# A change to a kernel

A Trainium2 kernel in raw Bass. Each change is traced through the code before it is run; then its result is given, and at the end why.

## The inputs

From the reference program:

~~~python
kernel_name = 'mk_adaln_d1_jaxref_r8_a8bb87'
~~~

The reference program's inputs, by name, type and shape:

~~~text
L0_attn_hidden_states: float32 [8, 512, 128]
L0_attn_in_proj_w: float32 [512, 128]
L0_attn_conv_w: float32 [256, 1, 4]
L0_attn_conv_b: float32 [256]
L0_attn_x_proj_w: float32 [40, 256]
L0_attn_dt_w: float32 [256, 8]
L0_attn_dt_b: float32 [256]
L0_attn_A_log: float32 [256, 16]
L0_attn_D: float32 [256]
L0_attn_out_proj_w: float32 [128, 256]
L0_ffn_router_w: float32 [128, 8]
L0_ffn_router_b: float32 [8]
L0_ffn_sw1: float32 [128, 256]
L0_ffn_sb1: float32 [256]
L0_ffn_sw2: float32 [256, 128]
L0_ffn_sb2: float32 [128]
L0_ffn_rw1: float32 [8, 128, 256]
L0_ffn_rb1: float32 [8, 256]
L0_ffn_rw2: float32 [8, 256, 128]
L0_ffn_rb2: float32 [8, 128]
L0_c: float32 [8, 128]
L0_wmod: float32 [128, 768]
~~~

## The kernel

This version passes the check below. Parts that the changes do not touch are left out, as marked.

~~~python
from contextlib import ExitStack
import concourse.bass as bass
from concourse import mybir
F32 = mybir.dt.float32
F32R = mybir.dt.float32r
ALU = mybir.AluOpType
ACT = mybir.ActivationFunctionType
AX = mybir.AxisListType
B, L, DM = 8, 512, 128
DI = 2 * DM
NS = 16
R = 8
KC = 4
E, H = 8, 256
P = 128
NT = L // P
Q = DI // P
HQ = H // P
NG = 4
NC = NS // NG
CH = NC * Q
M_UP = (E + 1) * HQ
GROUPS = 2
EG = E // GROUPS
DOWNS = GROUPS * NT
H1_ROWS = EG * HQ + 3
EPS = 1e-5
GATE_MIN = 0.25
STATE_RING = 4
DECAY_RING = 4
BC_RING = 2
POOL_INPUT_CHUNKS = (1, 4, 6)
ROW_RB1, ROW_SB1, ROW_CONVB, ROW_DTB, ROW_D, ROWS = 0, 16, 18, 20, 22, 24
SA, CA, GA, SB, CB, GB = range(6)
class Batch:
    def __init__(self, index, parity):
        self.i = index
        self.p = parity
def adaln_mamba_moe_kernel(nc, x, in_proj_w, conv_w, conv_b, x_proj_w, dt_w, dt_b, a_log, d_skip,
                           out_proj_w, router_w, router_b, sw1, sb1, sw2, sb2, rw1, rb1, rw2, rb2,
                           cond, wmod, out):
    bc_dram = nc.dram_tensor("bc_rows", [B, 2 * NS, L], F32).ap()
    gate_dram = nc.dram_tensor("gate_rows", [B, 2 * DM], F32).ap()
    with ExitStack() as ctx:
        def sb(name, shape, dtype=F32):
            return ctx.enter_context(nc.sbuf_tensor(name, shape, dtype))
        def sem(name):
            return ctx.enter_context(nc.semaphore(name))
        ident = sb("ident", [P, P])
        conv_in_wT = sb("conv_in_wT", [P, Q, KC, P])
        z_wT = sb("z_wT", [P, DI])
        xp_wT = sb("xp_wT", [P, Q, 2 * NS + R])
        small_w = sb("small_w", [P, Q * P])
        out_wT = sb("out_wT", [P, Q, DM])
        router_sb = sb("router_sb", [P, E])
        router_bias = sb("router_bias", [P, E])
        up_hi = sb("up_hi", [P, E + 1, H], F32R)
        up_lo = sb("up_lo", [P, E + 1, H], F32R)
        down_w = sb("down_w", [P, E + 1, HQ, DM])
        vec = sb("vec", [P, ROWS])
        a_neg = sb("a_neg", [P, Q, NS])
        modT = sb("modT", [P, 4, B])
        constants = sb("constants", [P, 2 * NT])
        minus_half, eps_tile = constants[:, 0:NT], constants[:, NT:2 * NT]
        before = sb("before", [P, E, E], mybir.dt.bfloat16)
        x_sb = sb("x_sb", [P, NT, DM])
        h_sb = sb("h_sb", [P, KC - 1 + L])
        du = sb("du", [P, 2, Q, L])
        skip = sb("skip", [P, Q, L])
        z_silu = sb("z_silu", [P, 2, NT, DI])
        rows = sb("rows", [P, L])
        delta = sb("delta", [P, 2, Q, L])
        decay = sb("decay", [P, DECAY_RING, NG, L])
        state = sb("state", [P, STATE_RING, NG, L])
        bc = sb("bc", [P, BC_RING, 2, NG, L])
        gT_mix = sb("gT_mix", [P, NT * DI])
        g_soft = sb("g_soft", [P, Q, L])
        x1 = sb("x1", [P, NT, DM])
        gates = sb("gates", [P, 2, DM])
        h2 = sb("h2", [P, L])
        h2_hi = sb("h2_hi", [P, L], F32R)
        h2_lo = sb("h2_lo", [P, L], F32R)
        h1 = sb("h1", [P, H1_ROWS, L])
        w9 = sb("w9", [P, NT, E + 1])
        out_sb = sb("out_sb", [P, NT, DM])
        table_scratch = sb("table_scratch", [P, 4])
        bn = sb("bn", [P, NT, 6])
        mean_var = sb("mean_var", [P, 2, NT, 2])
        rstd = sb("rstd", [P, 2, NT])
        router_stats = sb("router_stats", [P, 2 * NT + 1])
        rmax, rsum = router_stats[:, 0:NT], router_stats[:, NT:2 * NT]
        pace = router_stats[:, 2 * NT:2 * NT + 1]
        gT = gT_mix[:, :].rearrange("p (t c) -> p t c", t=NT)
        mix = gT_mix[:, :].rearrange("p (g e d) -> p g e d", g=2, e=EG)
        mix_second = h2[:, :].rearrange("p (t d) -> p t d", t=NT)
        gt_eq = gT_mix[:, 0:2 * NT * E * E].rearrange("p (g t e j) -> p g t e j", g=2, t=NT, e=E)
        lg, ex, pr, rank = (gT_mix[:, k * NT * E:(k + 1) * NT * E].rearrange("p (t e) -> p t e", t=NT)
                            for k in range(2 * E, 2 * E + 4))
        gated = gT_mix[:, 0:NT * DM].rearrange("p (t d) -> p t d", t=NT)
        xhat2 = out_sb
        bcdt = rows[0:2 * NS + R, :]
        w9T = rows[64:64 + E + 1, :]
        dt_wT = small_w[0:2 * NS + R, :].rearrange("p (q d) -> p q d", q=Q)
        down_bias = small_w[64:64 + E + 1, 0:DM]
        raw = state[:, :, :, :].rearrange("p r n t -> p (r n t)")
        in_raw = raw[:, 0:4 * DM].rearrange("p (j d) -> p j d", j=4)
        conv_raw = raw[:, 512:512 + Q * KC].rearrange("p (q k) -> p q k", q=Q)
        conv_in_raw = raw[:, 1024:2048].rearrange("p (q k d) -> p q k d", q=Q, k=KC)
        xp_raw = raw[0:2 * NS + R, 2048:2048 + DI]
        dt_raw = raw[:, 2560:2560 + Q * (2 * NS + R)].rearrange("p (q r) -> p q r", q=Q)
        out_raw = raw[:, 3072:3072 + DI]
        vec_raw = raw[0:ROWS, 3584:3584 + P]
        cond_raw = raw[0:B, 3712:3712 + DM]
        condT = raw[:, 3840:3840 + B]
        a_raw = raw[:, 3904:3904 + Q * NS].rearrange("p (q n) -> p q n", q=Q)
        gate_raw = raw[0:B, 4096:4096 + 2 * DM]
        gate_sign = raw[0:B, 4352:4352 + 2 * DM]
        gate_abs = raw[0:B, 4608:4608 + 2 * DM]
        wmod_sb = raw[:, 5120:5120 + 6 * DM]
        up_raw = raw[:, 5888:5888 + (E + 1) * H].rearrange("p (e h) -> p e h", e=E + 1)
        psum = ctx.enter_context(nc.psum_tensor("psum", [P, 8, 512], F32))
        Y = (psum[:, 0, :], psum[:, 1, :])
        WORK = (psum[:, 2, :], psum[:, 3, :])
        WIDE = psum[:, 4:6, :].rearrange("p a c -> p (a c)")
        OUTP = psum[:, 6, :]
        G_ROWS = psum[:, 6:8, :].rearrange("p a c -> p (a c)")
        MISC = psum[:, 7, :]
        MOD = psum[:, 6, 0:4 * B]
        GATES = psum[0:B, 6, 128:128 + 2 * DM]
        cond_in = sem("condition_in")
        vec_in = sem("vectors_in")
        taps_in = sem("convolution_in")
        proj_in = sem("projections_in")
        experts_in = sem("experts_in")
        x_in = sem("x_in")
        x1_in = sem("residual_and_gates_in")
        bc_stored = sem("bc_stored")
        b_in = [sem(f"b_in{i}") for i in range(BC_RING)]
        c_in = [sem(f"c_in{i}") for i in range(BC_RING)]
        gates_stored = sem("gates_stored")
        out_stored = sem("out_stored")
        const_made = sem("const_made")
        raw_ready = sem("conv_scaled")
        set_mm = sem("setup_matmul")
        set_ev = sem("setup_evacuated")
        cond_silu = sem("cond_silu")
        gate_steps = sem("gate_steps")
        a_exp = sem("a_exp")
        bn_done = sem("bn_done")
        stats_done = sem("stats_done")
        rstd_eps = sem("rstd_eps")
        rstd_done = sem("rstd_done")
        xhat_done = sem("xhat_done")
        xT_done = sem("xT_done")
        h_done = sem("h_done")
        conv_done = sem("conv_done")
        xb_done = sem("xb_done")
        z_done = sem("z_done")
        zs_done = sem("zs_done")
        xproj_done = sem("xproj_done")
        bcdt_done = sem("bcdt_done")
        dt_done = sem("dt_done")
        sp_abs = sem("softplus_abs")
        sp_relu = sem("softplus_relu")
        delta_step = sem("delta_steps")
        sp_exp = sem("softplus_exp")
        sp_ln = sem("softplus_ln")
        delta_done = sem("delta_done")
        skip_done = sem("skip_done")
        du_done = sem("du_done")
        decay_done = sem("decay_done")
        input_dve = sem("input_dve")
        input_pool = sem("input_pool")
        scan_done = sem("scan_done")
        read_done = sem("readout_done")
        yacc_done = sem("yacc_done")
        skip_acc = sem("skip_accumulated")
        gT_done = sem("gT_done")
        g_tr = sem("g_transposed")
        g_done = sem("g_done")
        oproj_done = sem("oproj_done")
        gated_done = sem("gated_done")
        x1_done = sem("x1_done")
        bn2_done = sem("bn2_done")
        stats2_done = sem("stats2_done")
        rstd2_eps = sem("rstd2_eps")
        rstd2_done = sem("rstd2_done")
        xhat2_done = sem("xhat2_done")
        x1T_done = sem("x1T_done")
        h2_done = sem("h2_done")
        h2_high = sem("h2_high")
        h2_split = sem("h2_split")
        up_high = sem("up_high")
        up_split = sem("up_split")
        router_mm = sem("router_matmul")
        lg_step = sem("router_logits_steps")
        router_exp = sem("router_exp")
        prob_step = sem("router_prob_steps")
        w9_done = sem("weights_done")
        w9T_mm = sem("weights_transposed")
        w9T_done = sem("weightsT_done")
        up_done = sem("up_done")
        gelu_done = sem("gelu_done")
        down_done = sem("down_done")
        shared_done = sem("shared_done")
        mixmul_done = sem("mixmul_done")
        mixsum_done = sem("mixsum_done")
        fin_step = sem("final_steps")
        out_done = sem("out_done")
        silu_table = sem("silu_table_loaded")
        exp_table = sem("exp_table_loaded")
        gelu_table = sem("gelu_table_loaded")
        block = ctx.enter_context(nc.Block())
        def chunks_after(b, c):
            return b.i * CH + (c + 1)
        pool_inputs = len(POOL_INPUT_CHUNKS)
        dve_inputs = CH - pool_inputs
        def inputs_after(b, c):
            if c in POOL_INPUT_CHUNKS:
                return input_pool, b.i * pool_inputs + POOL_INPUT_CHUNKS.index(c) + 1
            return input_dve, b.i * dve_inputs + len([k for k in range(c + 1)
                                                      if k not in POOL_INPUT_CHUNKS])
        CONSTS = 8
        EXPERT_LOADS = 8 * 16
        MM_COND, MM_VEC, MM_MOD, MM_TAPS, MM_PROJ = range(1, 6)
        EV_MOD, EV_TAPS, EV_PROJ = range(1, 4)
        UP_ROUND = (WIDE[:, 0:L], WIDE[:, L:2 * L], WORK[0], WORK[1])
        UP_REST = (WORK[0], WORK[1], OUTP)
        UP_WIDE = H1_ROWS - 1
        def up_bank(m):
            return UP_ROUND[m % 4] if m < UP_WIDE else UP_REST[(m - UP_WIDE) % 3]
        def up_before(m):
            return max([k for k in range(m) if up_bank(k) is up_bank(m)], default=None)
        def pipeline(eng, slots, setup=None):
            slots(None, None, None, Batch(0, 0))
            if setup:
                setup()
            slots(None, None, Batch(0, 0), Batch(1, 1))
            slots(Batch(0, 0), None, Batch(1, 1), Batch(2, 0))
            slots(Batch(1, 1), Batch(0, 0), Batch(2, 0), Batch(3, 1))
            with eng.Fori(2, B - 3, 2) as i:
                slots(Batch(i, 0), Batch(i - 1, 1), Batch(i + 1, 1), Batch(i + 2, 0))
                slots(Batch(i + 1, 1), Batch(i, 0), Batch(i + 2, 0), Batch(i + 3, 1))
            slots(Batch(B - 2, 0), Batch(B - 3, 1), Batch(B - 1, 1), None)
            slots(Batch(B - 1, 1), Batch(B - 2, 0), None, None)
            slots(None, Batch(B - 1, 1), None, None)
        @block.sync
        def _(sp):
            first = [
                (taps_in, in_raw, in_proj_w.rearrange("(j p) d -> p j d", p=P)),
                (taps_in, conv_raw, conv_w.rearrange("(q p) o k -> p q (o k)", p=P)),
                (proj_in, xp_raw[0:2 * NS, :], x_proj_w[R:R + 2 * NS, :]),
                (proj_in, xp_raw[2 * NS:2 * NS + R, :], x_proj_w[0:R, :]),
                (proj_in, out_raw, out_proj_w),
            ]
            experts = [
                (router_sb[:, :], router_w),
                (router_bias[:, :], router_b.partition_broadcast(P)),
                (up_raw[:, 0:E, :], rw1.rearrange("e d h -> d e h")),
                (up_raw[:, E, :], sw1),
                (down_w[:, 0:E, :, :], rw2.rearrange("e (q p) d -> p e q d", p=P)),
                (down_w[:, E, :, :], sw2.rearrange("(q p) d -> p q d", p=P)),
                (down_bias[0:E, :], rb2),
                (down_bias[E:E + 1, :], sb2.rearrange("(a d) -> a d", a=1)),
            ]
            sp.dma_start(x_sb[:, :, :], x[0].rearrange("(t p) d -> p t d", p=P)).then_inc(x_in, 16)
            for arrived, dst, src in first:
                sp.dma_start(dst, src).then_inc(arrived, 16)
            sp.wait_ge(const_made, CONSTS)
            sp.dma_start(dt_raw[:, :, 2 * NS:2 * NS + R],
                         dt_w.rearrange("(q p) r -> p q r", p=P)).then_inc(proj_in, 16)
            for dst, src in experts:
                sp.dma_start(dst, src).then_inc(experts_in, 16)
            sp.wait_ge(gate_steps, 4)
            sp.dma_start(gate_dram, gate_raw).then_inc(gates_stored, 16)
            sp.wait_ge(gates_stored, 16)
            def load_bc(b, pair):
                slot = pair % BC_RING
                for which, arrived in enumerate((b_in[slot], c_in[slot])):
                    if not (isinstance(b.i, int) and b.i * NC + pair < BC_RING):
                        sp.wait_ge(read_done if which else scan_done,
                                   chunks_after(b, Q * (pair - BC_RING) + Q - 1))
                    src = bc_dram[b.i, which * NS + pair * NG:which * NS + (pair + 1) * NG, :]
                    sp.dma_start(bc[:, slot, which, :, :].rearrange("p n t -> p (n t)"),
                                 src.rearrange("n t -> (n t)").partition_broadcast(P)
                                 ).then_inc(arrived, 16)
            def slots(b, a, n, m):
                if m and not (isinstance(m.i, int) and m.i == 0):
                    sp.wait_ge(xT_done, m.i)
                    sp.dma_start(x_sb[:, :, :],
                                 x[m.i].rearrange("(t p) d -> p t d", p=P)).then_inc(x_in, 16)
                if b:
                    load_bc(b, 2)
                if n:
                    sp.wait_ge(bcdt_done, n.i + 1)
                    sp.dma_start(bc_dram[n.i], bcdt[0:2 * NS, :]).then_inc(bc_stored, 16)
                if b:
                    load_bc(b, 3)
                if n:
                    sp.wait_ge(bc_stored, n.i * 16 + 16)
                    load_bc(n, 0)
                    load_bc(n, 1)
                if a:
                    sp.wait_ge(out_done, a.i + 1)
                    sp.dma_start(out[a.i].rearrange("(t p) d -> p t d", p=P),
                                 out_sb[:, :, :]).then_inc(out_stored, 16)
                if b:
                    sp.dma_start(x1[:, :, :],
                                 x[b.i].rearrange("(t p) d -> p t d", p=P)).then_inc(x1_in, 16)
                    sp.dma_start(gates[:, :, :].rearrange("p g d -> p (g d)"),
                                 gate_dram[b.i].partition_broadcast(P)).then_inc(x1_in, 16)
            pipeline(sp, slots)
            sp.wait_ge(out_stored, 16 * B)
        @block.gpsimd
        def _(pool):
            pool.memset(ident[:, :], 0.0).then_inc(const_made, 1)
            pool.memset(before[:, :, :], 1.0).then_inc(const_made, 1)
            pool.memset(minus_half, -0.5).then_inc(const_made, 1)
            pool.memset(eps_tile, EPS).then_inc(const_made, 1)
            pool.memset(dt_raw, 0.0).then_inc(const_made, 1)
            pool.memset(w9[:, :, :], 1.0).then_inc(const_made, 1)
            pool.wait_ge(const_made, 6)
            pool.affine_select(out=ident[:, :], in_=ident[:, :], pattern=[[-1, P]],
                               compare_op=ALU.not_equal, fill=1.0, base=0,
                               channel_multiplier=1).then_inc(const_made, 1)
            pool.affine_select(out=before[:, :, :], in_=before[:, :, :], pattern=[[1, E], [-1, E]],
                               compare_op=ALU.is_gt, fill=0.0, base=0,
                               channel_multiplier=0).then_inc(const_made, 1)
            def make_rstd(which, stats, eps_added, done, b):
                pool.wait_ge(stats, b.i + 1)
                pool.tensor_tensor(rstd[:, which, :], mean_var[:, which, :, 1], eps_tile,
                                   ALU.add).then_inc(eps_added, 1)
                pool.wait_ge(eps_added, b.i + 1)
                pool.tensor_tensor(rstd[:, which, :], rstd[:, which, :], minus_half,
                                   ALU.pow).then_inc(done, 1)
            def scan_input(b, c):
                if c in POOL_INPUT_CHUNKS:
                    pair, q = c // Q, c % Q
                    if c == POOL_INPUT_CHUNKS[0]:
                        pool.wait_ge(du_done, b.i + 1)
                    pool.wait_ge(b_in[pair % BC_RING], b.i * 32 + 16 * (pair // BC_RING + 1))
                    if not (isinstance(b.i, int) and b.i == 0 and c < STATE_RING):
                        pool.wait_ge(yacc_done, chunks_after(b, c - STATE_RING))
                    pool.tensor_tensor(state[:, c % STATE_RING, :, :], bc[:, pair % BC_RING, 0, :, :],
                                       du[:, b.p, q:q + 1, :].broadcast_to([P, NG, L]),
                                       ALU.mult).then_inc(input_pool, 1)
            def readout(b, c):
                pair = c // Q
                pool.wait_ge(scan_done, chunks_after(b, c))
                pool.wait_ge(c_in[pair % BC_RING], b.i * 32 + 16 * (pair // BC_RING + 1))
                pool.tensor_tensor(state[:, c % STATE_RING, :, :], state[:, c % STATE_RING, :, :],
                                   bc[:, pair % BC_RING, 1, :, :], ALU.mult).then_inc(read_done, 1)
            def delta_x(n):
                pool.wait_ge(delta_done, Q * n.i + Q)
                pool.wait_ge(xproj_done, n.i + 1)
                pool.wait_ge(skip_done, Q * n.i + Q)
                pool.tensor_tensor(du[:, n.p, :, :], du[:, n.p, :, :], delta[:, n.p, :, :],
                                   ALU.mult).then_inc(du_done, 1)
            def slots(b, a, n, m):
                for c in range(CH):
                    if b:
                        if c == 0:
                            scan_input(b, 0)
                        if c + 1 < CH:
                            scan_input(b, c + 1)
                        readout(b, c)
                    if a and c == 0:
                        make_rstd(1, stats2_done, rstd2_eps, rstd2_done, a)
                    if m and c == 3:
                        make_rstd(0, stats_done, rstd_eps, rstd_done, m)
                    if n and c == 6:
                        delta_x(n)
            pipeline(pool, slots)
        @block.tensor
        def _(pe):
            pe.wait_ge(const_made, CONSTS)
            pe.wait_ge(cond_in, 32)
            nc.tensor.transpose(psum[:, 2, 0:B], cond_raw, ident[0:B, 0:B]).then_inc(set_mm, 1)
            pe.wait_ge(vec_in, 6 * 16)
# ... lines 380 to 401 left out
                    nc.tensor.transpose(psum[:, 0, cols], in_raw[:, Q + q, :], ident[:, :])
                    nc.tensor.transpose(psum[:, 0, DI + q * P:DI + (q + 1) * P], out_raw[:, cols],
                                        ident[:, :])
                    nc.tensor.transpose(psum[0:2 * NS + R, 1, cols], dt_raw[:, q, :], ident[:, :])
                    last = nc.tensor.transpose(psum[:, 1, DI + q * 64:DI + q * 64 + 2 * NS + R],
                                               xp_raw[:, cols], ident[0:2 * NS + R, 0:2 * NS + R])
                last.then_inc(set_mm, 1)
            def y_start(b):
                if not (isinstance(b.i, int) and b.i == 0):
                    pe.wait_ge(gT_done, b.i)
                pe.wait_ge(skip_done, Q * b.i + Q)
                for q in range(Q):
                    for t in range(NT):
                        last = nc.tensor.matmul(Y[q][:, t * P:(t + 1) * P],
                                                skip[:, q, t * P:(t + 1) * P], ident[:, :],
                                                start=(t == 0), stop=False, is_transpose=True,
                                                skip_group_check=True)
                last.then_inc(skip_acc, 1)
            def y_add(b, c):
                q = c % Q
                pe.wait_ge(read_done, chunks_after(b, c))
                for s in range(NG):
                    for t in range(NT):
                        last = nc.tensor.matmul(Y[q][:, t * P:(t + 1) * P],
                                                state[:, c % STATE_RING, s, t * P:(t + 1) * P],
                                                ident[:, :], start=False,
                                                stop=(c >= CH - Q and s == NG - 1),
                                                is_transpose=True, skip_group_check=True)
                last.then_inc(yacc_done, 1)
            def x_transpose(m, n, a):
                pe.wait_ge(xhat_done, m.i + 1)
                if a:
                    pe.wait_ge(w9T_done, a.i + 1)
                elif n:
                    pe.wait_ge(bcdt_done, n.i + 1)
                for t in range(NT):
                    last = nc.tensor.transpose(MISC[:, t * P:(t + 1) * P], x_sb[:, t, :], ident[:, :])
                last.then_inc(xT_done, 1)
            def conv_in(n, q, taps=range(KC)):
                if q == 0:
                    if isinstance(n.i, int) and n.i == 0:
                        pe.wait_ge(set_ev, EV_TAPS)
                    pe.wait_ge(h_done, n.i + 1)
                    if not (isinstance(n.i, int) and n.i < 3):
                        pe.wait_ge(gelu_done, M_UP * (n.i - 2))
                    elif n.i > 0:
                        pe.wait_ge(sp_relu, Q * n.i)
                for k in taps:
                    last = nc.tensor.matmul(WORK[q], conv_in_wT[:, q, k, :], h_sb[:, k:k + L],
                                            start=(k == 0), stop=(k == KC - 1))
                if k == KC - 1:
                    last.then_inc(conv_done, 1)
            def z_proj(n, a, blocks):
                if blocks[0] > 0:
                    pass
                elif a and not (isinstance(a.i, int) and a.i == 0):
                    pe.wait_ge(mixmul_done, DOWNS * a.i)
                elif not (isinstance(n.i, int) and n.i == 0):
                    pe.wait_ge(zs_done, 2 * n.i)
                for t in blocks:
                    last = nc.tensor.matmul(WIDE[:, t * DI:(t + 1) * DI],
                                            h_sb[:, KC - 1 + t * P:KC - 1 + (t + 1) * P],
                                            z_wT[:, :], start=True, stop=True)
                last.then_inc(z_done, 1)
            def x_proj(n, a):
                if isinstance(n.i, int) and n.i == 0:
                    pe.wait_ge(set_ev, EV_PROJ)
                pe.wait_ge(xb_done, Q * n.i + Q)
                if a:
                    pe.wait_ge(g_done, a.i + 1)
                for q in range(Q):
                    last = nc.tensor.matmul(MISC[0:2 * NS + R, :], xp_wT[:, q, :], du[:, n.p, q, :],
                                            start=(q == 0), stop=(q == Q - 1))
                last.then_inc(xproj_done, 1)
            def dt_proj(n):
                pe.wait_ge(bcdt_done, n.i + 1)
                for q in range(Q):
                    nc.tensor.matmul(WORK[q], dt_wT[2 * NS:2 * NS + R, q, :],
                                     bcdt[2 * NS:2 * NS + R, :], start=True,
                                     stop=True).then_inc(dt_done, 1)
            def g_transpose(a, n):
                pe.wait_ge(gT_done, a.i + 1)
                if not (isinstance(a.i, int) and a.i == 0):
                    pe.wait_ge(fin_step, 3 * a.i - 2)
                if n:
                    pe.wait_ge(h_done, n.i + 1)
                else:
                    pe.wait_ge(w9T_done, a.i)
                for q in range(Q):
                    for t in range(NT):
                        last = nc.tensor.transpose(G_ROWS[:, q * L + t * P:q * L + (t + 1) * P],
                                                   gT[:, t, q * P:(q + 1) * P], ident[:, :])
                last.then_inc(g_tr, 1)
            def out_proj(a):
                pe.wait_ge(g_done, a.i + 1)
                for t in range(NT):
                    for q in range(Q):
                        last = nc.tensor.matmul(OUTP[:, t * DM:(t + 1) * DM],
                                                g_soft[:, q, t * P:(t + 1) * P], out_wT[:, q, :],
                                                start=(q == 0), stop=(q == Q - 1))
                last.then_inc(oproj_done, 1)
            def x1_transpose(a, n):
                pe.wait_ge(xhat2_done, a.i + 1)
                if n:
                    pe.wait_ge(bcdt_done, n.i + 1)
                for t in range(NT):
                    last = nc.tensor.transpose(MISC[:, t * P:(t + 1) * P], xhat2[:, t, :], ident[:, :])
                last.then_inc(x1T_done, 1)
            def router(a):
                if isinstance(a.i, int) and a.i == 0:
                    pe.wait_ge(experts_in, EXPERT_LOADS)
                pe.wait_ge(h2_done, a.i + 1)
                for t in range(NT):
                    last = nc.tensor.matmul(MISC[:, t * E:(t + 1) * E], h2[:, t * P:(t + 1) * P],
                                            router_sb[:, :], start=True, stop=True)
                last.then_inc(router_mm, 1)
            def up(a, n, m):
                if m == 0:
                    if isinstance(a.i, int) and a.i == 0:
                        pe.wait_ge(up_split, 1)
                    pe.wait_ge(h2_split, a.i + 1)
                    if n:
                        pe.wait_ge(zs_done, 2 * n.i + 2)
                    else:
                        pe.wait_ge(mixmul_done, DOWNS * a.i)
                before = up_before(m)
                if before is not None:
                    pe.wait_ge(gelu_done, M_UP * a.i + before + 1)
                elif up_bank(m) is OUTP:
                    pe.wait_ge(gated_done, a.i + 1)
                elif m >= 2:
                    if n:
                        pe.wait_ge(sp_relu, Q * n.i + m - 1)
                    else:
                        pe.wait_ge(gelu_done, M_UP * a.i)
                cols = slice((m % HQ) * P, (m % HQ + 1) * P)
                high, low = up_hi[:, m // HQ, cols], up_lo[:, m // HQ, cols]
                nc.tensor.matmul(up_bank(m), high, h2_hi[:, :], start=True, stop=False)
                nc.tensor.matmul(up_bank(m), high, h2_lo[:, :], start=False, stop=False)
                nc.tensor.matmul(up_bank(m), low, h2_hi[:, :], start=False,
                                 stop=True).then_inc(up_done, 1)
            def weights_transpose(a):
                pe.wait_ge(w9_done, a.i + 1)
                pe.wait_ge(lg_step, 3 * a.i + 1)
                for t in range(NT):
                    last = nc.tensor.transpose(MISC[0:E + 1, t * P:(t + 1) * P], w9[:, t, :],
                                               ident[:, :])
                last.then_inc(w9T_mm, 1)
            def down(a, group, t):
                ts = slice(t * P, (t + 1) * P)
                if group == 0 and t < 2:
                    pe.wait_ge(gelu_done, M_UP * a.i + UP_WIDE - 1 + t)
                else:
                    pe.wait_ge(mixmul_done, DOWNS * a.i + group * NT + t - 1)
                if group > 0 and t == 0:
                    pe.wait_ge(gelu_done, M_UP * a.i + M_UP - HQ)
                wide = UP_ROUND[t % 2]
                for e in range(EG):
                    for q in range(HQ):
                        m = (group * EG + e) * HQ + q
                        last = nc.tensor.matmul(wide[:, e * DM:(e + 1) * DM], h1[:, m % H1_ROWS, ts],
                                                down_w[:, group * EG + e, q, :],
                                                start=(q == 0), stop=(q == HQ - 1))
                last.then_inc(down_done, 1)
            def shared_down(a, t):
                ts = slice(t * P, (t + 1) * P)
                if t == 0:
                    pe.wait_ge(gelu_done, M_UP * a.i + M_UP)
                    pe.wait_ge(w9T_done, a.i + 1)
                for q in range(HQ):
                    nc.tensor.matmul(OUTP[:, ts], h1[:, (E * HQ + q) % H1_ROWS, ts],
                                     down_w[:, E, q, :], start=(q == 0), stop=False)
                nc.tensor.matmul(OUTP[:, ts], w9T[:, ts], down_bias[:, :], start=False,
                                 stop=True).then_inc(shared_done, 1)
            def slots(b, a, n, m):
                if a:
                    y_add(a, CH - 1)
                if n:
                    conv_in(n, 0)
                if a:
                    g_transpose(a, n)
                if b:
                    y_start(b)
                if n:
                    conv_in(n, 1, range(1))
                if a:
                    out_proj(a)
                if n:
                    conv_in(n, 1, range(1, KC))
                if b:
                    y_add(b, 0)
                if n:
                    x_proj(n, a)
                    z_proj(n, a, range(NT // 2))
                if a:
                    x1_transpose(a, n)
                if n:
                    z_proj(n, a, range(NT // 2, NT))
                    dt_proj(n)
                for k in range(H1_ROWS):
                    if a:
                        up(a, n, k)
                    if a and k == 1:
                        router(a)
                    if b and k in (3, 8):
                        y_add(b, 1 + k // 8)
                for t in range(NT):
                    if a:
                        down(a, 0, t)
                    if b and t in (1, 3):
                        y_add(b, 3 + t // 2)
                    if a and t == 1:
                        weights_transpose(a)
                for k in range(H1_ROWS, M_UP):
                    if a:
                        up(a, n, k)
                if b:
                    y_add(b, 5)
                for t in range(NT):
                    if a:
                        down(a, 1, t)
                        shared_down(a, t)
                    if m and t == 1:
                        x_transpose(m, n, a)
                    if b and t == 2:
                        y_add(b, 6)
            pipeline(pe, slots, setup)
        @block.scalar
        def _(act):
            loads = [
                (cond_in, cond_raw, cond),
                (cond_in, wmod_sb, wmod),
                (vec_in, vec_raw[ROW_RB1:ROW_SB1, :], rb1.rearrange("e (q p) -> (e q) p", p=P)),
                (vec_in, vec_raw[ROW_SB1:ROW_CONVB, :], sb1.rearrange("(q p) -> q p", p=P)),
                (vec_in, vec_raw[ROW_CONVB:ROW_DTB, :], conv_b.rearrange("(q p) -> q p", p=P)),
                (vec_in, vec_raw[ROW_DTB:ROW_D, :], dt_b.rearrange("(q p) -> q p", p=P)),
                (vec_in, vec_raw[ROW_D:ROWS, :], d_skip.rearrange("(q p) -> q p", p=P)),
                (vec_in, a_raw, a_log.rearrange("(q p) n -> p q n", p=P)),
            ]
            for arrived, dst, src in loads:
                act.dma_start(dst, src).then_inc(arrived, 16)
            act.wait_ge(set_mm, MM_COND)
            nc.scalar.activation(condT, psum[:, 2, 0:B], ACT.Silu).then_inc(cond_silu, 1)
            def setup():
                act.wait_ge(vec_in, 6 * 16)
                nc.scalar.activation(a_neg[:, :, :], a_raw, ACT.Exp).then_inc(a_exp, 1)
            def load_silu_table(before):
                if not (isinstance(before, int) and before == 0):
                    act.wait_ge(silu_table, before)
                nc.scalar.activation(table_scratch[:, 0:1], eps_tile[:, 0:1],
                                     ACT.Silu).then_inc(silu_table, 1)
            def load_gelu_table(a):
                if not (isinstance(a.i, int) and a.i == 0):
                    act.wait_ge(gelu_table, a.i)
                nc.scalar.activation(table_scratch[:, 2:3], eps_tile[:, 0:1],
                                     ACT.Gelu).then_inc(gelu_table, 1)
            def load_exp_table(before):
                if not (isinstance(before, int) and before == 0):
                    act.wait_ge(exp_table, before)
                nc.scalar.activation(table_scratch[:, 1:2], eps_tile[:, 0:1],
                                     ACT.Exp).then_inc(exp_table, 1)
            def decays(b, c):
                pair, q = c // Q, c % Q
                r = c % DECAY_RING
                if c == 0:
                    act.wait_ge(delta_done, Q * b.i + Q)
                if not (isinstance(b.i, int) and b.i == 0 and c < DECAY_RING):
                    act.wait_ge(scan_done, chunks_after(b, c - DECAY_RING))
                for s in range(NG):
                    k = pair * NG + s
                    last = nc.scalar.activation(decay[:, r, s, 1:L], delta[:, b.p, q, 1:L], ACT.Exp,
                                                scale=a_neg[:, q, k:k + 1])
                last.then_inc(decay_done, 1)
            def h_rows(n):
                act.wait_ge(xT_done, n.i + 1)
                if not (isinstance(n.i, int) and n.i == 0):
                    act.wait_ge(z_done, 2 * n.i)
                else:
                    act.wait_ge(set_ev, EV_MOD)
                nc.scalar.activation(h_sb[:, KC - 1:KC - 1 + L], MISC, ACT.Identity,
                                     scale=modT[:, 1, bass.ds(n.i, 1)],
                                     bias=modT[:, 0, bass.ds(n.i, 1)]).then_inc(h_done, 1)
            def x_silu(n, q):
                if q == 0 and not (isinstance(n.i, int) and n.i < 2):
                    act.wait_ge(scan_done, (n.i - 1) * CH)
                act.wait_ge(conv_done, Q * n.i + q + 1)
                nc.scalar.activation(du[:, n.p, q, :], WORK[q], ACT.Silu,
                                     bias=vec[:, ROW_CONVB + q:ROW_CONVB + q + 1]
                                     ).then_inc(xb_done, 1)
            def skip_term(n):
                act.wait_ge(delta_done, Q * n.i + Q)
                for q in range(Q):
                    act.wait_ge(xb_done, Q * n.i + q + 1)
                    nc.scalar.activation(skip[:, q, :], du[:, n.p, q, :], ACT.Identity,
                                         scale=vec[:, ROW_D + q:ROW_D + q + 1]).then_inc(skip_done, 1)
            def z_gate(n):
                act.wait_ge(z_done, 2 * n.i + 2)
                if not (isinstance(n.i, int) and n.i < 2):
                    act.wait_ge(gT_done, n.i - 1)
                zs = z_silu[:, n.p, :, :].rearrange("p t c -> p (t c)")
                for j in range(2):
                    nc.scalar.activation(zs[:, j * 512:(j + 1) * 512], WIDE[:, j * 512:(j + 1) * 512],
                                         ACT.Silu).then_inc(zs_done, 1)
            def bcdt_rows(n):
                act.wait_ge(xproj_done, n.i + 1)
                if not (isinstance(n.i, int) and n.i == 0):
                    act.wait_ge(bc_stored, n.i * 16)
                    act.wait_ge(dt_done, Q * n.i)
                nc.scalar.activation(bcdt[:, :], MISC[0:2 * NS + R, :], ACT.Copy).then_inc(bcdt_done, 1)
            def softplus_parts(n, a):
                if a:
                    act.wait_ge(oproj_done, a.i + 1)
                if isinstance(n.i, int) and n.i == 0:
                    nc.scalar.activation(table_scratch[:, 3:4], eps_tile[:, 0:1], ACT.Exp)
                for q in range(Q):
                    bias = vec[:, ROW_DTB + q:ROW_DTB + q + 1]
                    act.wait_ge(dt_done, Q * n.i + q + 1)
                    nc.scalar.activation(g_soft[:, q, :], WORK[q], ACT.Abs,
                                         bias=bias).then_inc(sp_abs, 1)
                    nc.scalar.activation(delta[:, n.p, q, :], WORK[q], ACT.Relu,
                                         bias=bias).then_inc(sp_relu, 1)
            def softplus_log(n):
                act.wait_ge(sp_abs, Q * n.i + Q)
                nc.scalar.activation(g_soft[:, :, :], g_soft[:, :, :], ACT.Exp,
                                     scale=-1.0).then_inc(sp_exp, 1)
                act.wait_ge(sp_exp, n.i + 1)
                act.wait_ge(sp_relu, Q * n.i + Q)
                if not (isinstance(n.i, int) and n.i == 0):
                    act.wait_ge(skip_acc, n.i)
                nc.scalar.activation(skip[:, :, :], g_soft[:, :, :], ACT.Ln,
                                     bias=1.0).then_inc(sp_ln, 1)
            def g_rows(a, n):
                act.wait_ge(g_tr, a.i + 1)
                act.wait_ge(delta_done, Q * a.i + 2 * Q if n or isinstance(a.i, int) and a.i < B - 1
                            else Q * B)
                nc.scalar.activation(g_soft[:, :, :].rearrange("p q t -> p (q t)"), G_ROWS,
                                     ACT.Copy).then_inc(g_done, 1)
            def h2_rows(a):
                act.wait_ge(x1T_done, a.i + 1)
                if not (isinstance(a.i, int) and a.i == 0):
                    act.wait_ge(fin_step, 3 * a.i - 1)
                nc.scalar.activation(h2[:, :], MISC, ACT.Identity, scale=modT[:, 3, bass.ds(a.i, 1)],
                                     bias=modT[:, 2, bass.ds(a.i, 1)]).then_inc(h2_done, 1)
                nc.scalar.activation(h2_hi[:, :], MISC, ACT.Identity,
                                     scale=modT[:, 3, bass.ds(a.i, 1)],
                                     bias=modT[:, 2, bass.ds(a.i, 1)]).then_inc(h2_high, 1)
            def router_e(a):
                act.wait_ge(lg_step, 3 * a.i + 3)
                nc.scalar.activation(ex[:, :, :], lg[:, :, :], ACT.Exp).then_inc(router_exp, 1)
            def weights_out(a):
                act.wait_ge(w9T_mm, a.i + 1)
                if not (isinstance(a.i, int) and a.i == 0):
                    act.wait_ge(shared_done, NT * a.i)
                nc.scalar.activation(w9T[:, :], MISC[0:E + 1, :], ACT.Copy).then_inc(w9T_done, 1)
            def gelu(a, m):
                act.wait_ge(up_done, M_UP * a.i + m + 1)
                if m >= H1_ROWS:
                    act.wait_ge(down_done, DOWNS * a.i + NT)
                elif m == 0 and not (isinstance(a.i, int) and a.i == 0):
                    act.wait_ge(shared_done, NT * a.i)
                bias = ROW_RB1 + m
                nc.scalar.activation(h1[:, m % H1_ROWS, :], up_bank(m), ACT.Gelu,
                                     bias=vec[:, bias:bias + 1]).then_inc(gelu_done, 1)
            def slots(b, a, n, m):
                if n:
# ... lines 767 to 781 left out
                if a:
                    load_exp_table(a.i)
                    router_e(a)
                    for k in range(H1_ROWS):
                        gelu(a, k)
                if b:
# ... lines 788 to 795 left out
                if a:
                    load_gelu_table(a)
                    for k in range(H1_ROWS, M_UP):
                        gelu(a, k)
                if b and n:
# ... lines 801 to 812 left out
        def _(dve):
# ... lines 814 to 856 left out
            def stats(n):
                dve.wait_ge(x_in, 16 * n.i + 16)
                for t in range(NT):
                    last = nc.vector.bn_stats(bn[:, t, :], x_sb[:, t, :])
                last.then_inc(bn_done, 1)
                dve.wait_ge(bn_done, n.i + 1)
                nc.vector.memset(pace, 0.0)
                for t in range(NT):
                    last = nc.vector.bn_aggr(mean_var[:, 0, t, :], bn[:, t, :])
                last.then_inc(stats_done, 1)
            def xhat(n):
                dve.wait_ge(rstd_done, n.i + 1)
                for t in range(NT):
                    last = nc.vector.tensor_scalar(x_sb[:, t, :], x_sb[:, t, :],
                                                   mean_var[:, 0, t, 0:1], rstd[:, 0, t:t + 1],
                                                   ALU.subtract, ALU.mult)
                last.then_inc(xhat_done, 1)
# ... lines 874 to 889 left out
            def scan_input(b, c):
                if c not in POOL_INPUT_CHUNKS:
                    pair, q = c // Q, c % Q
                    if c == 0:
                        dve.wait_ge(du_done, b.i + 1)
                    dve.wait_ge(b_in[pair % BC_RING], b.i * 32 + 16 * (pair // BC_RING + 1))
                    if not (isinstance(b.i, int) and b.i == 0 and c < STATE_RING):
                        dve.wait_ge(yacc_done, chunks_after(b, c - STATE_RING))
                    nc.vector.tensor_tensor(state[:, c % STATE_RING, :, :],
                                            bc[:, pair % BC_RING, 0, :, :],
                                            du[:, b.p, q:q + 1, :].broadcast_to([P, NG, L]),
                                            ALU.mult).then_inc(input_dve, 1)
            def scan(b, c):
                dve.wait_ge(decay_done, chunks_after(b, c))
                dve.wait_ge(*inputs_after(b, c))
                s = state[:, c % STATE_RING, :, :].rearrange("p n t -> p (n t)")
                nc.vector.tensor_tensor_scan(s, decay[:, c % DECAY_RING, :, :].rearrange(
                    "p n t -> p (n t)"), s, 0.0, ALU.mult, ALU.add).then_inc(scan_done, 1)
            def gate_y(a):
                dve.wait_ge(yacc_done, chunks_after(a, CH - 1))
                dve.wait_ge(zs_done, 2 * a.i + 2)
                if not (isinstance(a.i, int) and a.i == 0):
                    dve.wait_ge(mixsum_done, DOWNS * a.i)
                nc.vector.tensor_tensor(
                    gT.rearrange("p t (q c) -> p q t c", q=Q),
                    psum[:, 0:2, :].rearrange("p q (t c) -> p q t c", t=NT),
                    z_silu[:, a.p, :, :].rearrange("p t (q c) -> p q t c", q=Q),
                    ALU.mult).then_inc(gT_done, 1)
# ... lines 918 to 935 left out
            def x1hat(a):
                dve.wait_ge(rstd2_done, a.i + 1)
                if not (isinstance(a.i, int) and a.i == 0):
                    dve.wait_ge(out_stored, 16 * a.i)
                for t in range(NT):
                    last = nc.vector.tensor_scalar(xhat2[:, t, :], x1[:, t, :],
                                                   mean_var[:, 1, t, 0:1], rstd[:, 1, t:t + 1],
                                                   ALU.subtract, ALU.mult)
                last.then_inc(xhat2_done, 1)
# ... lines 945 to 958 left out
            def top2(a):
# ... lines 960 to 987 left out
                nc.vector.scalar_tensor_tensor(out=w9[:, :, 0:E], in0=rank[:, :, :], scalar=1.5,
                                               in1=pr[:, :, :], op0=ALU.is_lt,
                                               op1=ALU.mult).then_inc(w9_done, 1)
            def mix_block(a, group, t):
                j = group * NT + t
                if j == 0:
                    dve.wait_ge(w9_done, a.i + 1)
# ... lines 995 to 997 left out
                nc.vector.tensor_tensor(
                    mix[:, j % 2, :, :], UP_ROUND[t % 2].rearrange("p (e d) -> p e d", e=EG),
                    w9[:, t, group * EG:(group + 1) * EG].unsqueeze(2).broadcast_to([P, EG, DM]),
                    ALU.mult).then_inc(mixmul_done, 1)
                dve.wait_ge(mixmul_done, DOWNS * a.i + j + 1)
                nc.vector.tensor_reduce((mix_second if group else out_sb)[:, t, :],
                                        mix[:, j % 2, :, :].rearrange("p e d -> p d e"), AX.X,
                                        ALU.add).then_inc(mixsum_done, 1)
            def split_up_weights():
                dve.wait_ge(experts_in, EXPERT_LOADS)
                nc.vector.tensor_copy(up_hi[:, :, :], up_raw).then_inc(up_high, 1)
                dve.wait_ge(up_high, 1)
                nc.vector.tensor_tensor(up_lo[:, :, :], up_raw, up_hi[:, :, :].bitcast(F32),
                                        ALU.subtract).then_inc(up_split, 1)
            def split_h2(a):
                dve.wait_ge(h2_high, a.i + 1)
                if not (isinstance(a.i, int) and a.i == 0):
                    dve.wait_ge(up_done, M_UP * a.i)
                nc.vector.tensor_tensor(h2_lo[:, :], h2[:, :], h2_hi[:, :].bitcast(F32),
                                        ALU.subtract).then_inc(h2_split, 1)
            def finish_sum(a):
                dve.wait_ge(mixsum_done, DOWNS * a.i + DOWNS)
                dve.wait_ge(shared_done, NT * a.i + NT)
                nc.vector.tensor_tensor(out_sb[:, :, :], out_sb[:, :, :],
                                        OUTP.rearrange("p (t d) -> p t d", t=NT),
                                        ALU.add).then_inc(fin_step, 1)
            def finish(a):
                dve.wait_ge(fin_step, 3 * a.i + 1)
                nc.vector.tensor_tensor(out_sb[:, :, :], out_sb[:, :, :], mix_second,
                                        ALU.add).then_inc(fin_step, 1)
                dve.wait_ge(fin_step, 3 * a.i + 2)
                nc.vector.tensor_tensor(out_sb[:, :, :], out_sb[:, :, :],
                                        gates[:, 1:2, :].broadcast_to([P, NT, DM]),
                                        ALU.mult).then_inc(fin_step, 1)
                dve.wait_ge(fin_step, 3 * a.i + 3)
                nc.vector.tensor_tensor(out_sb[:, :, :], out_sb[:, :, :], x1[:, :, :],
                                        ALU.add).then_inc(out_done, 1)
# ... lines 1035 to 1097 left out
_INS = ["L0_attn_hidden_states", "L0_attn_in_proj_w", "L0_attn_conv_w", "L0_attn_conv_b",
# ... lines 1099 to 1102 left out
_OUTS = [((B, L, DM), "float32")]
def kernel(**inputs):
# ... lines 1105 to 1110 left out
    for name in _INS:
        a = _np.ascontiguousarray(inputs[name])
        arrays[f"in_{name}_dram"] = a
        args.append(nc.dram_tensor(f"in_{name}_dram", a.shape, _mybir.dt.from_np(a.dtype),
                                   kind="ExternalInput").ap())
    for i, (shape, dtype) in enumerate(_OUTS):
        dt = _mybir.dt.from_np(_np.dtype(dtype))
        args.append(nc.dram_tensor(f"out_{i}_dram", shape, dt, kind="ExternalOutput").ap())
# ... lines 1119 to 1122 left out
~~~

## The check

Each version is built for the chip and then run in the instruction-level simulator with its race detector on. The run must end, and the outputs must be finite and agree with the reference within bounds. A version can fail by a data race, a semaphore race, a deadlock, NaN or inf, wrong values, a read of memory that it has not written, or a refusal by the build. The simulator fills memory that was never written with NaN and refuses most reads of bytes that still belong to an earlier tile.

## Change 1, to the kernel above

~~~diff
--- before.py
+++ after.py
@@ -23,7 +23,7 @@
 GROUPS = 2
 EG = E // GROUPS
 DOWNS = GROUPS * NT
-H1_ROWS = EG * HQ + 3
+H1_ROWS = EG * HQ + 2
 EPS = 1e-5
 GATE_MIN = 0.25
 STATE_RING = 4
@@ -226,7 +226,7 @@
         EV_MOD, EV_TAPS, EV_PROJ = range(1, 4)
         UP_ROUND = (WIDE[:, 0:L], WIDE[:, L:2 * L], WORK[0], WORK[1])
         UP_REST = (WORK[0], WORK[1], OUTP)
-        UP_WIDE = H1_ROWS - 1
+        UP_WIDE = EG * HQ
         def up_bank(m):
             return UP_ROUND[m % 4] if m < UP_WIDE else UP_REST[(m - UP_WIDE) % 3]
         def up_before(m):
@@ -549,9 +549,9 @@
                 last.then_inc(w9T_mm, 1)
             def down(a, group, t):
                 ts = slice(t * P, (t + 1) * P)
-                if group == 0 and t < 2:
-                    pe.wait_ge(gelu_done, M_UP * a.i + UP_WIDE - 1 + t)
-                else:
+                if group == 0 and t == 0:
+                    pe.wait_ge(gelu_done, M_UP * a.i + UP_WIDE)
+                elif group > 0 or t >= 2:
                     pe.wait_ge(mixmul_done, DOWNS * a.i + group * NT + t - 1)
                 if group > 0 and t == 0:
                     pe.wait_ge(gelu_done, M_UP * a.i + M_UP - HQ)
~~~

### Trace

1. Hunks in order.
   - `H1_ROWS` goes from 11 to 10. It sets the shape of `h1`, the modulus `m % H1_ROWS`, and the split of the `up` and `gelu` loops.
   - `UP_WIDE` goes from 10 to 8. It decides which PSUM bank `up_bank(m)` picks: WIDE (4, 5), WORK (2, 3) or OUTP (6).
   - `down` has new waits. Group 0, t=0 waits `gelu_done` ≥ 18a+8, group 0, t=1 waits nothing, and the rest wait `mixmul_done` as before.

2. Banks by hand. m=0..7 use `UP_ROUND[m % 4]`: 4,5,2,3,4,5,2,3. From m=8, `UP_REST[(m - 8) % 3]` gives 8→2, 9→3, 10→6, 11→2, 12→3, 13→6, 14→2, 15→3, 16→6, 17→2. `up_before` compares with `is`; `WORK[0]` and `WORK[1]` are the same Python objects in both tuples. So `up_before` gives 8→6, 9→7, 10→None, 11→8, 12→9, 13→10, 16→13, 17→14. Each reuse waits for `gelu_done` 18a+before+1, the reader of the old contents.

3. Is m=10, the first write to OUTP, ordered after the out-projection is read? `elif up_bank(m) is OUTP: pe.wait_ge(gated_done, a.i + 1)` catches it. The DVE line that increments `gated_done` is left out. The printed chain gT, `g_transpose`, `out_proj` precedes every `up` on PE, so PE issues nothing late that the gate could need. At the other end, `shared_down` at t=0 waits `gelu_done` 18a+18, which covers the gelu of m=16, the last OUTP round.

4. Does `down(a,0,0)` overwrite bank 4 too early? Its bank held m=0 and m=4. The wait for 18a+8 means gelus 0..7 are complete. It also covers its inputs: e=0..3, q=0..1 read h1 rows 0..7. `down(a,0,1)` writes bank 5, last read by gelu 5, and reads the same eight rows. It has no wait of its own, but PE met 18a+8 just before it, and no later `up` touches banks 4 or 5. Gelus 8 and 9 may still be reading banks 2 and 3, which are different banks, so no collision arises.

5. Later downs: t=2 waits `mixmul_done` 8a+1 (j=0 read bank 4), t=3 waits 8a+2, and group 1, t=0 waits 8a+3 and `gelu_done` 18a+16. These values are those of the old `else`; the new `elif group > 0 or t >= 2` covers exactly that remainder.

6. Row reuse in `h1`: m=8, 9 hold rows 8, 9, and m=10..17 hold rows 0..7. `gelu` for m ≥ 10 waits `down_done` 8a+4, the end of all group 0 readers of rows 0..7. Group 1 reads m=8..15, rows 8, 9, 0..5. `shared_down` reads `(E * HQ + q) % H1_ROWS`, 16%10=6 and 17%10=7, as written. For the next batch, gelu m=0 waits `shared_done` 4a. The Trainium skill's TensorE page states that matmuls complete in program order, so that also covers the last group 1 down.

7. Can moving m=10 into the second loop form a cycle? PE now issues up 0..9, downs of group 0, then up 10..17. ACT runs gelu 0..9, middle decays, then gelu 10..17. Up 8 and 9 need gelus 6 and 7; up 11 and 12 need gelus 8 and 9, all in ACT's first loop. Up 13 needs gelu 10, which follows ACT's middle work and waits for four downs that PE already issued. Formerly up 14 was the first to need a second-loop gelu. No `y_add` lies between up 12 and up 14, so the scan work before ACT's second loop gains no dependency on a blocked PE instruction. Parts of ACT `slots` are left out.

8. Loop side effects: `if b and k in (3, 8)` still sees k=8 in `range(10)`, so `y_add` 1 and 2 both issue. `k == 1` still calls the router. `yacc_done` keeps eight increments per batch.

9. WORK across batches: m=2, 3 wait `sp_relu` 2n+1 and 2n+2, or all earlier gelus without n. The last WORK users, m=17 and m=15, are read before `gelu_done` reaches 18(a+1). `conv_in` waits 18(n−2) from n=3: n=3 needs 18, batch 0 whole. WIDE is retaken by `z_proj` under `mixmul_done` 8a, now with fewer gelu readers.

10. Operands keep their shapes and banks' sizes; `h1` shrinks by 2 KiB per partition. Bias rows use unreduced m.

11. Weighing: no ordering gap or wrong row followed from any hunk. The riskiest new access is the unguarded write of `down(a,0,1)` to bank 5, closed by `pe.wait_ge(gelu_done, M_UP * a.i + UP_WIDE)` one trip earlier. The forecast is a pass, with left-out `mix_block` and `slots` lines as the remaining doubt.

Verdict before the run: it passes the check (chance of passing: 94 in 100).

### Result

The version passed the check.

## Why change 1 passed

A near version failed with a data race:

~~~text
PsumBankConflict: PSUM bank conflict (core 0): PE WRITE(psum) and the earlier Activation READ(psum) both use PSUM bank 4, partitions 0-31, and nothing orders them: the earlier instruction is Activation instruction #121 and engine PE is only synchronized with Activation instructions through #120.
Prior Instruction I-3321 : ACT Activation wait:S[up_done]>=9 out=[dt.float32@h1_set+4096:[[5120, 128], [1, 512]]] in=[dt.float32@psum_set+2048:[[4096, 128], [1, 512]], dt.float32@vec_set+8:[[24, 128], [1, 1]], 1, 0] func=ActivationFunctionType.Gelu  update:S[gelu_done]++1
[cut]
~~~

From that version to this one:

~~~diff
--- before.py
+++ after.py
@@ -227,5 +227,5 @@
         UP_ROUND = (WIDE[:, 0:L], WIDE[:, L:2 * L], WORK[0], WORK[1])
         UP_REST = (WORK[0], WORK[1], OUTP)
-        UP_WIDE = H1_ROWS - 1
+        UP_WIDE = EG * HQ
         def up_bank(m):
             return UP_ROUND[m % 4] if m < UP_WIDE else UP_REST[(m - UP_WIDE) % 3]
@@ -550,7 +550,7 @@
             def down(a, group, t):
                 ts = slice(t * P, (t + 1) * P)
-                if group == 0 and t < 2:
-                    pe.wait_ge(gelu_done, M_UP * a.i + UP_WIDE - 1 + t)
-                else:
+                if group == 0 and t == 0:
+                    pe.wait_ge(gelu_done, M_UP * a.i + UP_WIDE)
+                elif group > 0 or t >= 2:
                     pe.wait_ge(mixmul_done, DOWNS * a.i + group * NT + t - 1)
                 if group > 0 and t == 0:
~~~

The place most easily broken is the first group 0 down of a batch, which writes bank 4 while a gelu may still read it. In this version `UP_WIDE = EG * HQ` is 8, so m=8 and m=9 go to `WORK[0]` and `WORK[1]`, banks 2 and 3. Bank 4 was last used by m=0 and m=4, bank 5 by m=1 and m=5. `pe.wait_ge(gelu_done, M_UP * a.i + UP_WIDE)` waits for eight gelus, which covers those readers and the h1 rows 0..7 that the down reads.

The near version had `UP_WIDE = H1_ROWS - 1`. The message shows `h1` with a partition step of 5120 elements, which is 10 rows of 512, so `UP_WIDE` was 9. Then m=8 used `UP_ROUND[0]`, bank 4, while `down` at t=0 waited for `gelu_done` ≥ 18a+8, one short of m=8's gelu. The message names that gelu: `wait:S[up_done]>=9`, output row 8, PSUM bank 4, with PE synchronized only through the Activation instruction before it.

The rule, from the PSUM page and the message, is that two engines on one bank and quadrant must be ordered. Here m=8 leaves bank 4, so the wait for eight is enough.

On a chip. No chip run of this version is shown, and a pass in the simulator leaves that open.

The trace in hindsight. Steps 2 and 4 decided it: the bank list puts m=8 and m=9 in banks 2 and 3, and the wait for 18a+8 covers every reader of banks 4 and 5.

Step 7 holds in "Formerly up 14 was the first to need a second-loop gelu". With `H1_ROWS` 11 and `UP_WIDE` 10, m=10, 11, 12 took `WORK[0]`, `WORK[1]`, OUTP. Up 13 reused m=10's bank, whose gelu was in the first loop, and up 14 reused m=11's, the first in the second loop. 

Step 3 rests on the left-out increment of `gated_done`, and step 7 on left-out parts of ACT `slots`. The pass settles both doubts for this run.

To carry over. When a ring size also sets which PSUM banks are used, recompute the last reader of each bank and compare it with the count that the next writer of that bank waits for.
